# A change to a kernel

A Trainium2 kernel in raw Bass. Each change is traced through the code before it is run; then its result is given, and at the end why.

## The inputs

From the reference program:

~~~python
kernel_name = 'mk_audio_tower_d1_tok_audfeat1024_r4_1b0c00'
~~~

The reference program's inputs, by name, type and shape:

~~~text
x: float32 [16, 375, 256]
L0_tok_W: float32 [256, 768]
L0_tok_b: float32 [256]
L0_attn_Wi: float32 [768, 256]
L0_attn_conv_w: float32 [384, 1, 4]
L0_attn_conv_b: float32 [384]
L0_attn_Wg: float32 [768, 384]
L0_attn_bg: float32 [768]
L0_attn_forget_base: float32 [384]
L0_attn_Wo: float32 [256, 384]
L0_ffn_w1: float32 [1024, 256]
L0_ffn_b1: float32 [1024]
L0_ffn_w2: float32 [256, 1024]
L0_ffn_b2: float32 [256]
~~~

## The kernel

This version passes the check below. Parts that the changes do not touch are left out, as marked.

~~~python
from contextlib import ExitStack
import concourse.bass as bass
from concourse import mybir
ALU = mybir.AluOpType
ACT = mybir.ActivationFunctionType
F32 = mybir.dt.float32
F32R = mybir.dt.float32r
P = 128
NSEQ = 16
T_IN = 375
DIM = 256
SHIFTS = (0, 3, 6)
T = T_IN - SHIFTS[-1]
TP = T + 1
TT = 123
NT = T // TT
KX = DIM // P
HID = 384
KH = HID // P
FF = 1024
KF = FF // P
PART = ((0, 5), (5, 8))
LAST_PART = ((0, 3), (3, 6), (6, 8))
TAPS = 4
NJ = len(SHIFTS) * KX
LN_EPS = 1e-5
BETA_EPS = 1e-6
GATE_C = -8.0
S_CONVW, S_CONVB, S_BG, S_BASE, S_B1 = 0, 12, 15, 21, 24
S_COLS = 32
SP_STEPS = 20
BANK_FG = (7, 0, 1, 5, 6, 4)
BANK_T2 = (2, 3)
BANK_TOK = (7, 0, 1)
BANK_E = (5, 6, 4, 2, 3, 1, 5, 6)
BANK_T1 = (7, 0)
BANK_T1_FIRST = (5, 6)
BANK_E_NEXT_LAST = (7, 0, 1, 2, 3, 5, 6, 4)
BANK_ATT_LAST = (7, 0, 1)
BANK_T2_LAST = (7, 0)
BANK_FFN_LAST = (7, 0, 4)
BANK_U = (7, 0, 1)
BANK_GATE = (2, 3, 4)
BANK_ATT = (5, 6, 4)
BANK_FFN = 2
def need(eng, sem, value):
    if isinstance(value, int) and value <= 0:
        return
    eng.wait_ge(sem, value)
def parts(n):
    return LAST_PART if at(n, NSEQ - 1) else PART
def e_banks(n):
    return BANK_E_NEXT_LAST if at(n, NSEQ - 2) else BANK_E
def at(i, k):
    return isinstance(i, int) and i == k
def tower(nc, xT, wtokT, wiT, wgT, woT, w1T, w2T, params, rows, out):
    with ExitStack() as ctx:
        def sb(name, shape, dt=F32):
            return ctx.enter_context(nc.sbuf_tensor(name, shape, dt))
        def sem(name):
            return ctx.enter_context(nc.semaphore(name))
        ps = ctx.enter_context(nc.psum_tensor("ps", [P, 8, 512], F32))
        tok_wh, tok_wl = sb("tok_wh", [P, NJ, DIM], F32R), sb("tok_wl", [P, NJ, DIM], F32R)
        wi_h, wi_l = sb("wi_h", [P, KX, 2 * HID], F32R), sb("wi_l", [P, KX, 2 * HID], F32R)
        wg_h, wg_l = sb("wg_h", [P, KH, 2 * HID], F32R), sb("wg_l", [P, KH, 2 * HID], F32R)
# ... lines 66 to 69 left out
        par = sb("par", [P, S_COLS])
        row = sb("row", [P, 2, DIM])
        alpha1 = sb("alpha1", [P, KF])
        alpha2 = sb("alpha2", [P, DIM])
# ... lines 74 to 85 left out
        ffn_s = sb("ffn_s", [P, NT, DIM])
        xn1, xn2 = sb("xn1", [P, NT, DIM]), sb("xn2", [P, NT, DIM])
# ... lines 88 to 94 left out
        uc = sb("uc", [P, KH, T])
# ... lines 96 to 100 left out
        beta = sb("beta", [P, KH, T])
        state = sb("state", [P, KH, T])
        y_h, y_l = sb("y_h", [P, KH, T], F32R), sb("y_l", [P, KH, T], F32R)
        g = sb("g", [P, KF, T])
        stage_c = g[:, :, :].rearrange("p a b -> p (a b)")[:, 0:KH * 2 * HID]
# ... lines 106 to 110 left out
        out_stored = [sem("out_stored0"), sem("out_stored1")]
        consts_ready, ident_zero, ident_ready, pads_ready = (
            sem("consts_ready"), sem("ident_zero"), sem("ident_ready"), sem("pads_ready"))
        w_hi, w_lo = sem("w_hi"), sem("w_lo")
        sp_step, sp_exp = sem("sp_step"), sem("sp_exp")
        sign_part, signs_ready = sem("sign_part"), sem("signs_ready")
        folded = sem("folded")
        abs_ready, alpha_sum, alpha_ready = sem("abs_ready"), sem("alpha_sum"), sem("alpha_ready")
        x_hi, x_split = sem("x_hi"), sem("x_split")
        tok_done, h_ready = sem("tok_done"), sem("h_ready")
# ... lines 121 to 123 left out
        xn1_ready, t1_done, xa_hi, xa_lo = sem("xn1_ready"), sem("t1_done"), sem("xa_hi"), sem("xa_lo")
        gi_done = sem("gi_done")
        tap0_ready, taps, u_hi, u_lo = sem("tap0_ready"), sem("taps"), sem("u_hi"), sem("u_lo")
        gate_ready = sem("gate_ready")
        fg_done, tanh_ready = sem("fg_done"), sem("tanh_ready")
        decay_ready, sq_ready, ln_ready, beta_ready = (
            sem("decay_ready"), sem("sq_ready"), sem("ln_ready"), sem("beta_ready"))
        v_ready, xt_ready, scanned, y_ready, y_hi, y_lo = (
            sem("v_ready"), sem("xt_ready"), sem("scanned"), sem("y_ready"), sem("y_hi"), sem("y_lo"))
        att_done, h2_ready = sem("att_done"), sem("h2_ready")
        xn2_ready, t2_done, xb_hi, xb_lo = sem("xn2_ready"), sem("t2_done"), sem("xb_hi"), sem("xb_lo")
        ff1_done, g_ready, g_hi, g_lo = sem("ff1_done"), sem("g_ready"), sem("g_hi"), sem("g_lo")
        ffn_done, ffn_scaled, outb_ready, out_ready = (
            sem("ffn_done"), sem("ffn_scaled"), sem("outb_ready"), sem("out_ready"))
        def raw(a):
            return a.bitcast(F32)
        def steps(eng, body):
# ... lines 141 to 144 left out
                body(2 * pair + 1, 1)
            for i in (NSEQ - 2, NSEQ - 1):
                body(i, i % 2)
        def exists(i):
            return not isinstance(i, int) or 0 <= i < NSEQ
        block = ctx.enter_context(nc.Block())
        @block.sync
        def _(sp_eng):
            def load(n, p):
                need(sp_eng, x_split, n - 1)
                sp_eng.dma_start(x_raw[:, p], xT[n]).then_inc(in_x[p], 16)
            def store(n, p):
                need(sp_eng, out_ready, n + 1)
                sp_eng.dma_start(out[n], outb[0:TT, p]).then_inc(out_stored[p], 16)
            def store_tiles(n, p):
                for t in range(NT):
# ... lines 161 to 163 left out
            for k in (0, 1):
                cols = slice(k * NJ // 2 * DIM, (k + 1) * NJ // 2 * DIM)
                sp_eng.dma_start(stage_a[:, cols], wtokT[:, cols]).then_inc(in_tok[k], 16)
            sp_eng.dma_start(stage_b[:, 0:KX * 2 * HID], wiT).then_inc(in_wi, 16)
            load(1, 1)
            sp_eng.dma_start(stage_c[:, :], wgT).then_inc(in_wg, 16)
            sp_eng.wait_ge(w_hi, 2)
            sp_eng.wait_ge(w_lo, 2)
            sp_eng.dma_start(stage_a[:, :], w1T).then_inc(in_w1, 16)
            sp_eng.wait_ge(w_hi, 4)
            sp_eng.wait_ge(w_lo, 3 + KH)
            sp_eng.dma_start(stage_c[:, 0:KH * DIM], woT).then_inc(in_wo, 16)
            sp_eng.dma_start(stage_b[:, :], w2T).then_inc(in_w2, 16)
            def body(i, p):
                if exists(i + 2):
                    load(i + 2, p)
                if exists(i - 1):
                    store(i - 1, 1 - p)
            steps(sp_eng, body)
            store_tiles(NSEQ - 1, (NSEQ - 1) % 2)
            sp_eng.wait_ge(out_stored[0], 16 * (NSEQ // 2))
            sp_eng.wait_ge(out_stored[1], 16 * (NSEQ // 2 - 1 + NT))
        @block.gpsimd
        def _(pool):
# ... lines 188 to 197 left out
            def split_x(n, p):
                pool.wait_ge(x_hi, n + 1)
                hi, lo = (x1_h, x1_l) if at(n, 1) else (x_h[:, :, :], x_l[:, :, :])
                pool.tensor_tensor(lo, x_raw[:, p], raw(hi), ALU.subtract).then_inc(x_split, 1)
            def rsqrt(n, which):
                pool.wait_ge(veps_ready[which], n + 1)
                pool.tensor_tensor(rstd[which][0:TT, :], var_eps[which][0:TT, :], mhalf[0:TT, :],
                                   ALU.pow).then_inc(rstd_ready[which], 1)
# ... lines 206 to 223 left out
            def body(i, p):
                if at(i, 1):
                    residual(0, 0)
                if exists(i + 1) and not at(i, 0):
                    rsqrt(i + 1, 0)
                if at(i, 1):
                    fold(1, stage_b, DIM)
                if exists(i + 2):
                    split_x(i + 2, p)
                if at(i, 0):
                    fold(0, stage_a, FF)
                else:
                    residual(i, p)
                if exists(i - 1):
                    finish(i - 1, 1 - p)
            def finish(n, p):
                pool.wait_ge(outb_ready, n + 1)
                pool.wait_ge(ffn_scaled, n + 1)
                pool.tensor_tensor(outb[0:TT, p], outb[0:TT, p], ffn_s[0:TT], ALU.add).then_inc(out_ready, 1)
            split_x(0, 0)
            split_x(1, 1)
            rsqrt(0, 0)
            rsqrt(1, 0)
            pool.wait_ge(tok_done, 6)
            for padded in (u_h, u_l):
                pool.memset(raw(padded[:, :, T:TP]), 0.0).then_inc(pads_ready, 1)
            pool.wait_ge(in_row, 16)
            steps(pool, body)
        @block.scalar
        def _(act):
            act.dma_start(par[:, :], params).then_inc(in_par, 16)
            act.dma_start(row[:, :, :], rows.partition_broadcast(P)).then_inc(in_row, 16)
            act.wait_ge(sp_step, 2)
            act.activation(sp[:, 2], sp[:, 1], ACT.Exp, scale=-1.0).then_inc(sp_exp, 1)
            def hi_part(dst, src, arrived):
                act.wait_ge(arrived, 16)
                act.activation(dst, src, ACT.Copy).then_inc(w_hi, 1)
            def magnitudes(k, stage):
                act.wait_ge(signs_ready, k + 1)
                act.activation(stage[:, :], stage[:, :], ACT.Abs).then_inc(abs_ready, 1)
            def x_part(n, p):
                act.wait_ge(in_x[p], 8 * (n - p) + 16)
                if not at(n, 1):
                    need(act, tok_done, 3 * n)
                dst = x1_h if at(n, 1) else x_h[:, :, :]
                act.activation(dst, x_raw[:, p], ACT.Copy).then_inc(x_hi, 1)
# ... lines 270 to 276 left out
            def xa_parts(n, banks):
                for c in range(KX):
                    act.wait_ge(t1_done, 2 * n + c + 1)
                    if c == 0:
                        need(act, gi_done, 6 * n)
                    act.activation(xa_h[:, c, 0:T], ps[:, banks[c], 0:T], ACT.Copy).then_inc(xa_hi, 1)
            def last_tap(n, chunks=range(KH)):
                for c in chunks:
                    act.wait_ge(gi_done, 6 * n + c + 1)
                    if c == 0:
                        need(act, v_ready, n)
                        need(act, u_lo, 3 * n)
                    act.activation(uc[:, c], ps[:, BANK_U[c], 0:T], ACT.Identity,
                                   scale=par[:, S_CONVW + TAPS * c + 3:S_CONVW + TAPS * c + 4],
                                   bias=par[:, S_CONVB + c:S_CONVB + c + 1]).then_inc(tap0_ready, 1)
            def gate_gelu(n, p):
                for c in range(KH):
                    act.wait_ge(gi_done, 6 * n + KH + c + 1)
                    if c == 0:
                        need(act, y_ready, n - 1)
                    act.activation(gate[:, p, c], ps[:, BANK_GATE[c], 0:T], ACT.Gelu).then_inc(gate_ready, 1)
            def u_parts(n):
                need(act, fg_done, 6 * n)
                for c in range(KH):
                    act.wait_ge(taps, 9 * n + 6 + c + 1)
                    act.activation(u_h[:, c, 0:T], uc[:, c], ACT.Copy).then_inc(u_hi, 1)
            def gates_tanh(n, ms=range(2 * KH)):
                for m in ms:
                    act.wait_ge(fg_done, 6 * n + m + 1)
                    if m == 0:
                        need(act, scanned, 3 * n)
                    if m == KH:
                        need(act, y_lo, n)
                    dst = decay[:, m] if m < KH else state[:, m - KH]
                    act.activation(dst, ps[:, BANK_FG[m], 0:T], ACT.Tanh, scale=0.5,
                                   bias=half_bg[:, m:m + 1]).then_inc(tanh_ready, 1)
            def xb_parts(n, banks=BANK_T2):
                for c in range(KX):
                    act.wait_ge(t2_done, 2 * n + c + 1)
                    if c == 0:
                        need(act, ff1_done, 8 * n)
                    act.activation(xb_h[:, c, 0:T], ps[:, banks[c], 0:T], ACT.Copy).then_inc(xb_hi, 1)
            def decays(n):
                act.preload_act_table_set("natural_log_exp_and_others")
                for c in range(KH):
                    if at(n, 0):
                        last_tap(1, [c])
                    act.wait_ge(tanh_ready, 6 * n + c + 1)
                    act.activation(decay[:, c], decay[:, c], ACT.Exp, scale=decay_c[:, c:c + 1],
                                   bias=decay_c[:, c:c + 1]).then_inc(decay_ready, 1)
                if at(n, NSEQ - 1):
                    xb_parts(n - 1)
                else:
                    act.wait_ge(decay_ready, 3 * n + 3)
                    need(act, xt_ready, n)
                    act.activation(beta[:, :, :], decay[:, :, :], ACT.Square).then_inc(sq_ready, 1)
                act.wait_ge(sq_ready, n + 1)
                act.activation(beta[:, :, :], beta[:, :, :], ACT.Ln, scale=-0.25,
                               bias=ln_bias[:, 0:1]).then_inc(ln_ready, 1)
                act.wait_ge(ln_ready, n + 1)
                act.activation(beta[:, :, :], beta[:, :, :], ACT.Exp, scale=0.5).then_inc(beta_ready, 1)
            def ffn_gelu(n, half, chunks=None):
                for c in chunks or range(*parts(n)[half]):
                    act.wait_ge(ff1_done, 8 * n + c + 1)
                    if c == parts(n)[half][0]:
                        need(act, g_lo, 2 * n if at(n, NSEQ - 1) else 2 * n - 1 + half)
                    act.activation(g[:, c], ps[:, e_banks(n)[c], 0:T], ACT.Gelu, scale=alpha1[:, c:c + 1],
                                   bias=par[:, S_B1 + c:S_B1 + c + 1]).then_inc(g_ready, 1)
            def ffn_hi(n, half):
                a, b = parts(n)[half]
                act.wait_ge(g_ready, 8 * n + b)
                need(act, ffn_done, n)
                act.activation(g_h[:, a:b], g[:, a:b],
                               ACT.Copy).then_inc(g_hi, 1)
            def y_part_chunk(n, c):
                act.wait_ge(y_ready, n + 1 + c)
                if c == 0:
                    act.wait_ge(att_done, 3 * n)
                act.activation(y_h[:, c], state[:, c], ACT.Copy).then_inc(y_hi, 1)
            def y_part(n):
                act.wait_ge(y_ready, n + 1)
                need(act, att_done, 3 * n)
                act.activation(y_h[:, :, :], state[:, :, :], ACT.Copy).then_inc(y_hi, 1)
            act.wait_ge(in_par, 16)
            xa_parts(0, BANK_T1_FIRST)
            last_tap(0)
            gate_gelu(0, 0)
            xa_parts(1, BANK_T1_FIRST)
            u_parts(0)
            hi_part(wo_h[:, :, :].rearrange("p a b -> p (a b)"), stage_c[:, 0:KH * DIM], in_wo)
            def first(i, p):
                gates_tanh(0)
                act.wait_ge(sp_step, SP_STEPS)
                decays(0)
                u_parts(1)
                gate_gelu(1, 1)
                y_part(0)
                x_part(2, 0)
                magnitudes(0, stage_a)
            def last(i, p):
                n = NSEQ - 1
                gates_tanh(n, range(KH))
                decays(n)
                gates_tanh(n, range(KH, 2 * KH))
                ffn_gelu(n - 1, 0, range(0, 3))
                y_part_chunk(n, 0)
                ffn_gelu(n - 1, 0, range(3, 4))
# ... lines 384 to 389 left out
            def body(i, p):
                if at(i, 0):
                    return first(i, p)
                if at(i, NSEQ - 1):
                    return last(i, p)
                gates_tanh(i)
                if at(i, 1):
                    magnitudes(1, stage_b)
                    decays(i)
                    xb_parts(i - 1)
                    act.wait_ge(w_lo, 4 + KH)
                    act.wait_ge(alpha_ready, 1)
                else:
                    xb_parts(i - 1)
                    decays(i)
                ffn_gelu(i - 1, 0, range(0, 4))
                xa_parts(i + 1, BANK_T1)
                ffn_gelu(i - 1, 0, range(4, 5))
                ffn_hi(i - 1, 0)
                ffn_gelu(i - 1, 1)
                y_part(i)
                last_tap(i + 1)
                ffn_hi(i - 1, 1)
                gate_gelu(i + 1, 1 - p)
                if exists(i + 2):
                    x_part(i + 2, p)
                u_parts(i + 1)
# ... lines 417 to 423 left out
        def _(dve):
# ... lines 425 to 456 left out
            def lo_part(k, dst, src, hi):
                dve.wait_ge(w_hi, k)
                dve.tensor_tensor(dst, src, raw(hi), ALU.subtract).then_inc(w_lo, 1)
            def flat(a):
                return a[:, :, :].rearrange("p a b -> p (a b)")
# ... lines 462 to 465 left out
            def signs(k, dst, stage, arrived):
                dve.wait_ge(arrived, 16)
                dve.tensor_scalar(dst, stage, 0.0, None, ALU.is_lt).then_inc(sign_part, 1)
                dve.wait_ge(sign_part, k)
                dve.scalar_tensor_tensor(out=dst, in0=stage, scalar=0.0, in1=raw(dst), op0=ALU.is_gt,
                                         op1=ALU.subtract).then_inc(signs_ready, 1)
            def add_tok(n, p):
                for t in range(NT):
                    dve.wait_ge(tok_done, 3 * n + t + 1)
                    if t == 0:
                        need(dve, outb_ready, n - 1)
                    dve.tensor_tensor(h[0:TT, p, t], ps[0:TT, BANK_TOK[t], 0:DIM], row[0:TT, 0],
                                      ALU.add).then_inc(h_ready, 1)
                    dve.wait_ge(h_ready, 3 * n + t + 1)
                    dve.bn_stats(stats[0][0:TT, t], h[0:TT, p, t]).then_inc(bn_ready[0], 1)
            def moments(n, which):
                st, mo = stats[which][0:TT], moment[which]
                dve.wait_ge(bn_ready[which], 3 * n + 3)
                dve.tensor_tensor(mo[0:TT, :, 0:2], st[:, :, 1:3], st[:, :, 4:6], ALU.add).then_inc(sums_ready[which], 1)
                dve.tensor_tensor(mo[0:TT, :, 2], st[:, :, 1], st[:, :, 4], ALU.subtract).then_inc(sums_ready[which], 1)
                dve.wait_ge(sums_ready[which], 2 * n + 2)
                dve.tensor_scalar(mo[0:TT, :, 3], mo[0:TT, :, 1], 1.0 / DIM, LN_EPS, ALU.mult,
                                  ALU.add).then_inc(terms_ready[which], 1)
                dve.scalar_tensor_tensor(out=mo[0:TT, :, 4], in0=mo[0:TT, :, 2], scalar=0.25, in1=mo[0:TT, :, 2],
                                         op0=ALU.mult, op1=ALU.mult).then_inc(terms_ready[which], 1)
                dve.tensor_scalar(mean[which][0:TT, :], mo[0:TT, :, 0], 0.5, None, ALU.mult).then_inc(
                    terms_ready[which], 1)
                dve.wait_ge(terms_ready[which], 3 * n + 3)
                dve.tensor_tensor(var_eps[which][0:TT, :], mo[0:TT, :, 3], mo[0:TT, :, 4], ALU.add).then_inc(
                    veps_ready[which], 1)
            def norm(n, p, which, xn, ready, transposed):
                dve.wait_ge(rstd_ready[which], n + 1)
                need(dve, transposed, 2 * n)
                for t in range(NT):
                    dve.tensor_scalar(xn[0:TT, t], h[0:TT, p, t], mean[which][0:TT, t:t + 1],
                                      rstd[which][0:TT, t:t + 1], ALU.subtract, ALU.mult).then_inc(ready, 1)
            def xa_low(n, banks):
                for c in range(KX):
                    dve.wait_ge(xa_hi, 2 * n + c + 1)
                    dve.tensor_tensor(xa_l[:, c, 0:T], ps[:, banks[c], 0:T], raw(xa_h[:, c, 0:T]),
                                      ALU.subtract).then_inc(xa_lo, 1)
            def conv(n, delays):
                for d in delays:
                    for c in range(KH):
                        if d == 1:
                            dve.wait_ge(tap0_ready, 3 * n + c + 1)
                        else:
                            dve.wait_ge(taps, 9 * n + 3 * (d - 2) + c + 1)
                        w = S_CONVW + TAPS * c + 3 - d
                        dve.scalar_tensor_tensor(out=uc[:, c, d:T], in0=ps[:, BANK_U[c], 0:T - d],
                                                 scalar=par[:, w:w + 1], in1=uc[:, c, d:T],
                                                 op0=ALU.mult, op1=ALU.add).then_inc(taps, 1)
            def u_low(n):
                for c in range(KH):
                    dve.wait_ge(u_hi, 3 * n + c + 1)
                    dve.tensor_tensor(u_l[:, c, 0:T], uc[:, c], raw(u_h[:, c, 0:T]), ALU.subtract).then_inc(u_lo, 1)
            def input_term(n):
                dve.wait_ge(tanh_ready, 6 * n + 6)
                dve.scalar_tensor_tensor(out=state[:, :, :], in0=state[:, :, :], scalar=1.0, in1=uc[:, :, :],
                                         op0=ALU.add, op1=ALU.mult).then_inc(v_ready, 1)
            def xb_low(n, banks=BANK_T2):
                for c in range(KX):
                    dve.wait_ge(xb_hi, 2 * n + c + 1)
                    dve.tensor_tensor(xb_l[:, c, 0:T], ps[:, banks[c], 0:T], raw(xb_h[:, c, 0:T]),
                                      ALU.subtract).then_inc(xb_lo, 1)
            def scale_input(n):
                dve.wait_ge(v_ready, n + 1)
                dve.wait_ge(beta_ready, n + 1)
                dve.tensor_tensor(state[:, :, :], state[:, :, :], beta[:, :, :], ALU.mult).then_inc(xt_ready, 1)
            def recur(n):
                dve.wait_ge(xt_ready, n + 1)
                for c in range(KH):
                    dve.tensor_tensor_scan(state[:, c], decay[:, c], state[:, c], 0.0, ALU.mult,
                                           ALU.add).then_inc(scanned, 1)
            def gated(n, p):
                dve.wait_ge(scanned, 3 * n + 3)
                dve.wait_ge(gate_ready, 3 * n + 3)
                dve.tensor_tensor(state[:, :, :], state[:, :, :], gate[:, p], ALU.mult).then_inc(y_ready, 1)
            def y_low(n):
                dve.wait_ge(y_hi, n + 1)
                dve.tensor_tensor(y_l[:, :, :], state[:, :, :], raw(y_h[:, :, :]), ALU.subtract).then_inc(y_lo, 1)
            def ffn_low(n, half):
                a, b = parts(n)[half]
                dve.wait_ge(g_hi, 2 * n + half + 1)
                dve.tensor_tensor(g_l[:, a:b], g[:, a:b], raw(g_h[:, a:b]), ALU.subtract).then_inc(g_lo, 1)
            def add_att(n, p):
                banks = BANK_ATT_LAST if at(n, NSEQ - 1) else BANK_ATT
                for t in range(NT):
                    dve.wait_ge(att_done, 3 * n + t + 1)
                    dve.tensor_tensor(h[0:TT, p, t], h[0:TT, p, t], ps[0:TT, banks[t], 0:DIM],
                                      ALU.add).then_inc(h2_ready, 1)
                for t in range(NT):
                    dve.wait_ge(h2_ready, 3 * n + t + 1)
                    dve.bn_stats(stats[1][0:TT, t], h[0:TT, p, t]).then_inc(bn_ready[1], 1)
                moments(n, 1)
            def scale_ffn(n):
                dve.wait_ge(ffn_done, n + 1)
                need(dve, out_ready, n)
                prod = ps[0:TT, BANK_FFN:BANK_FFN + 2].rearrange("p b n -> p (b n)")
                for t in range(NT):
                    ins = dve.tensor_tensor(ffn_s[0:TT, t], prod[:, t * DIM:(t + 1) * DIM], alpha2[0:TT, :],
                                            ALU.mult)
                ins.then_inc(ffn_scaled, 1)
            def wg_low(k):
                cols = slice(k * 2 * HID, (k + 1) * 2 * HID)
                lo_part(4, wg_l[:, k], stage_c[:, cols], wg_h[:, k])
            dve.wait_ge(in_row, 16)
            add_tok(0, 0)
            moments(0, 0)
            norm(0, 0, 0, xn1, xn1_ready, t1_done)
            add_tok(1, 1)
            wg_low(0)
            xa_low(0, BANK_T1_FIRST)
            moments(1, 0)
            wg_low(1)
            norm(1, 1, 0, xn1, xn1_ready, t1_done)
            wg_low(2)
            conv(0, (1, 2, 3))
            u_low(0)
            xa_low(1, BANK_T1_FIRST)
            softplus()
            lo_part(5, flat(wo_l), stage_c[:, 0:KH * DIM], flat(wo_h))
            def first(i, p):
                signs(1, flat(w1_sign), stage_a[:, :], in_w1)
                input_term(0)
                conv(1, (1, 2, 3))
                scale_input(0)
                u_low(1)
                recur(0)
                gated(0, 0)
                y_low(0)
                signs(2, flat(w2_sign), stage_b[:, :], in_w2)
            def last(i, p):
# ... lines 599 to 622 left out
                def low_chunk(c):
                    dve.wait_ge(y_hi, n + 1 + c)
                    dve.tensor_tensor(y_l[:, c], state[:, c], raw(y_h[:, c]), ALU.subtract).then_inc(y_lo, 1)
# ... lines 626 to 638 left out
                low_chunk(1)
                low_chunk(2)
                ffn_low(n - 1, 0)
                ffn_low(n - 1, 1)
                add_att(n, p)
                norm(n, p, 1, xn2, xn2_ready, t2_done)
                scale_ffn(n - 1)
            def body(i, p):
                if at(i, 0):
                    return first(i, p)
                if at(i, NSEQ - 1):
                    return last(i, p)
                input_term(i)
                if at(i, 1):
                    add_att(0, 0)
                    norm(0, 0, 1, xn2, xn2_ready, t2_done)
                    dve.wait_ge(alpha_sum, 1)
                    dve.tensor_scalar(alpha1[:, :], ps[:, BANK_ATT[2], 0:2 * KF:2], 1.0 / DIM, None,
                                      ALU.mult).then_inc(alpha_ready, 1)
                xb_low(i - 1)
                add_tok(i + 1, 1 - p)
                moments(i + 1, 0)
                scale_input(i)
                norm(i + 1, 1 - p, 0, xn1, xn1_ready, t1_done)
                recur(i)
                xa_low(i + 1, BANK_T1)
                gated(i, p)
                ffn_low(i - 1, 0)
                y_low(i)
                conv(i + 1, (1,))
                ffn_low(i - 1, 1)
                conv(i + 1, (2, 3))
                u_low(i + 1)
                if at(i, 1):
                    dve.wait_ge(alpha_sum, 2)
                    dve.tensor_scalar(alpha2[:, :], ps[:, BANK_FFN + 1, 0:DIM], 1.0 / FF, None,
                                      ALU.mult).then_inc(alpha_ready, 1)
                add_att(i, p)
                norm(i, p, 1, xn2, xn2_ready, t2_done)
                scale_ffn(i - 1)
            steps(dve, body)
# ... lines 680 to 685 left out
            dve.wait_ge(out_ready, n)
            for t in range(NT):
                dve.wait_ge(ffn_done, n + 1 + t)
                dve.tensor_tensor(ffn_s[0:TT, t], ps[0:TT, BANK_FFN_LAST[t], 0:DIM], alpha2[0:TT, :],
                                  ALU.mult).then_inc(ffn_scaled, 1)
                dve.wait_ge(ffn_scaled, n + 1 + t)
                dve.tensor_tensor(outb[0:TT, p, t], outb[0:TT, p, t], ffn_s[0:TT, t], ALU.add).then_inc(out_ready, 1)
        @block.tensor
        def _(pe):
            def split_product(acc, pairs, first=True, last=True):
                for k, (a, b) in enumerate(pairs):
                    ins = pe.matmul(acc, a, b, start=(first and k == 0), stop=(last and k == len(pairs) - 1))
                return ins
            def A(n):
                pe.wait_ge(x_split, n + 1)
                xs = (x1_h, x1_l) if at(n, 1) else (x_h, x_l)
                for t in range(NT):
                    if at(n, 1):
                        pe.wait_ge(h_ready, t + 1)
                    else:
                        need(pe, tanh_ready, 6 * (n - 1) + t + 1)
                    for j in range(NJ):
                        if at(n, 0) and t == 0 and j % (NJ // 2) == 0:
                            pe.wait_ge(w_lo, 1 + 2 * j // NJ)
                        f0 = t * TT + SHIFTS[j // KX]
                        xh, xl = (x[:, j % KX, f0:f0 + TT] for x in xs)
                        ins = split_product(ps[0:TT, BANK_TOK[t], 0:DIM],
                                            [(xh, tok_wh[:, j]), (xh, tok_wl[:, j]), (xl, tok_wh[:, j])],
                                            j == 0, j == NJ - 1)
                    ins.then_inc(tok_done, 1)
            def transposes(n, xn, ready, banks, done):
                for t in range(NT):
                    pe.wait_ge(ready, 3 * n + t + 1)
                    for c in range(KX):
                        ins = pe.transpose(ps[:, banks[c], t * TT:(t + 1) * TT], xn[0:TT, t, c * P:(c + 1) * P],
                                           ident[0:TT, 0:TT])
                        if t == NT - 1:
                            ins.then_inc(done, 1)
            def B(n, prev):
                for m in range(2 * KH):
                    held = {2: 5, 3: 3, 4: 4, 5: 2}
                    if exists(prev) and m in held:
                        pe.wait_ge(g_ready, 8 * prev + held[m] + 1)
                    if at(n, 0) and m < KH:
                        pe.wait_ge(h_ready, NT + m + 1)
                    if at(n, 1) and m in (0, 1, 2, 5):
                        pe.wait_ge(tanh_ready, m + 1)
                    bank = BANK_U[m] if m < KH else BANK_GATE[m - KH]
                    f0 = HID + m * P if m < KH else (m - KH) * P
                    for k in range(KX):
                        wh, wl = wi_h[:, k, f0:f0 + P], wi_l[:, k, f0:f0 + P]
                        if m == 0:
                            pe.wait_ge(xa_lo, 2 * n + k + 1)
                        ins = split_product(ps[:, bank, 0:TP], [(wh, xa_h[:, k]), (wl, xa_h[:, k]), (wh, xa_l[:, k])],
                                            k == 0, k == KX - 1)
                    ins.then_inc(gi_done, 1)
            def C(n, ms=range(2 * KH)):
                for m in ms:
                    if at(n, 1):
                        if m == 2 * KH - 1:
                            pe.wait_ge(gate_ready, 6)
                    elif m >= KH:
                        need(pe, h2_ready, 3 * (n - 1) + (m - KH) + 1)
                    if at(n, 0) and m == KH:
                        pe.wait_ge(xa_lo, 4)
                    for k in range(KH):
                        wh, wl = wg_h[:, k, m * P:(m + 1) * P], wg_l[:, k, m * P:(m + 1) * P]
                        if m == 0:
                            pe.wait_ge(u_lo, 3 * n + k + 1)
                        ins = split_product(ps[:, BANK_FG[m], 0:TP], [(wh, u_h[:, k]), (wl, u_h[:, k]), (wh, u_l[:, k])],
                                            k == 0, k == KH - 1)
                    ins.then_inc(fg_done, 1)
            def D(n, prev):
                banks = BANK_ATT_LAST if at(n, NSEQ - 1) else BANK_ATT
                for t in range(NT):
                    if at(n, 0):
                        pe.wait_ge(tanh_ready, 6 + KH + t + 1)
                    elif at(n, NSEQ - 1):
                        pe.wait_ge(g_ready, 8 * prev + t + 1)
                    elif t < 2:
                        pe.wait_ge(g_ready, 8 * prev + 7 + t)
                    else:
                        pe.wait_ge(gate_ready, 3 * (n + 1) + 3)
                    for k in range(KH):
                        if t == 0 and (k == 0 or at(n, NSEQ - 1)):
                            pe.wait_ge(y_lo, n + 1 + k)
                        yh, yl = (y[:, k, t * TT:(t + 1) * TT] for y in (y_h, y_l))
                        ins = split_product(ps[0:TT, banks[t], 0:DIM],
                                            [(yh, wo_h[:, k]), (yh, wo_l[:, k]), (yl, wo_h[:, k])],
                                            k == 0, k == KH - 1)
                    ins.then_inc(att_done, 1)
            def E(n, half):
                for c in range(*parts(n)[half]):
                    if at(n, 0) and c == 2:
                        pe.wait_ge(alpha_ready, 1)
                    if at(n, NSEQ - 2):
                        held = {0: 1, 1: 2, 2: 3, 5: 4, 6: 5, 7: 6}
                        if c in held:
                            pe.wait_ge(tanh_ready, 6 * (n + 1) + held[c])
                    elif c < 3 and exists(n + 1):
                        pe.wait_ge(tanh_ready, 6 * (n + 1) + 4 + c)
                    if at(n, NSEQ - 1) and c == 3:
                        pe.wait_ge(ffn_scaled, n)
                    if c >= 6 and not at(n, NSEQ - 2):
                        pe.wait_ge(g_ready, 8 * n + c - 5)
                    for k in range(KX):
                        if c == 0:
                            pe.wait_ge(xb_lo, 2 * n + k + 1)
                        w = w1_sign[:, k, c * P:(c + 1) * P]
                        ins = split_product(ps[:, e_banks(n)[c], 0:TP], [(w, xb_h[:, k]), (w, xb_l[:, k])],
                                            k == 0, k == KX - 1)
                    ins.then_inc(ff1_done, 1)
            def ffn_pairs(t, a, b):
                return [(gp[:, c, t * TT:(t + 1) * TT], w2_sign[:, c]) for c in range(a, b) for gp in (g_h, g_l)]
            def F(n):
                if exists(n + 2):
                    pe.wait_ge(gate_ready, 3 * (n + 2) + 2)
                if at(n, 0):
                    pe.wait_ge(alpha_ready, 2)
                prod = ps[0:TT, BANK_FFN:BANK_FFN + 2].rearrange("p b n -> p (b n)")
                for t in range(NT):
                    for k, (a, b) in enumerate(parts(n)):
                        if t == 0:
                            pe.wait_ge(g_lo, 2 * n + k + 1)
                        ins = split_product(prod[:, t * DIM:(t + 1) * DIM], ffn_pairs(t, a, b), a == 0, b == KF)
                ins.then_inc(ffn_done, 1)
            def F_last(n):
                for k, (a, b) in enumerate(parts(n)):
                    pe.wait_ge(g_lo, 2 * n + k + 1)
                    for t in range(NT):
                        ins = split_product(ps[0:TT, BANK_FFN_LAST[t], 0:DIM], ffn_pairs(t, a, b), a == 0, b == KF)
                        if b == KF:
                            ins.then_inc(ffn_done, 1)
            A(0)
            A(1)
            pe.wait_ge(ident_ready, 1)
            transposes(0, xn1, xn1_ready, BANK_T1_FIRST, t1_done)
            pe.wait_ge(w_lo, 3)
            pe.wait_ge(pads_ready, 4)
            B(0, -1)
            transposes(1, xn1, xn1_ready, BANK_T1_FIRST, t1_done)
            pe.wait_ge(w_lo, 3 + KH)
            pe.wait_ge(pads_ready, 6)
            def body(i, p):
                if at(i, 0):
                    C(0)
                    B(1, -1)
                    return
                if at(i, NSEQ - 1):
                    C(i, range(KH))
                    pe.wait_ge(ffn_scaled, i - 1)
                    transposes(i - 1, xn2, xn2_ready, BANK_T2, t2_done)
                    C(i, range(KH, 2 * KH))
                    E(i - 1, 0)
                    E(i - 1, 1)
                    D(i, i - 1)
                    F(i - 1)
                    return
                C(i)
                if at(i, 1):
                    pe.wait_ge(w_lo, 4 + KH)
                    D(0, -1)
                    A(2)
                    pe.wait_ge(consts_ready, 3)
                    pe.wait_ge(folded, 1)
                    pe.wait_ge(h2_ready, 3)
                    for c in range(KF):
                        ins = pe.matmul(ps[:, BANK_ATT[2], 2 * c:2 * c + 2], stage_a[:, c * P:(c + 1) * P],
                                        ones[:, 0:2], start=True, stop=True)
                    ins.then_inc(alpha_sum, 1)
                    transposes(0, xn2, xn2_ready, BANK_T2, t2_done)
                else:
                    pe.wait_ge(ffn_scaled, i - 1)
                    transposes(i - 1, xn2, xn2_ready, BANK_T2, t2_done)
                    A(i + 1)
                E(i - 1, 0)
                transposes(i + 1, xn1, xn1_ready, BANK_T1, t1_done)
                E(i - 1, 1)
                B(i + 1, i - 1)
                if at(i, 1):
                    pe.wait_ge(folded, 4)
                    pe.wait_ge(gate_ready, 3 * (i + 1) + 2)
                    pe.matmul(ps[:, BANK_FFN + 1, 0:DIM], ones[:, :], stage_b[:, 0:DIM], start=True,
                              stop=True).then_inc(alpha_sum, 1)
                D(i, i - 1)
                F(i - 1)
# ... lines 872 to 880 left out
def kernel(x, L0_tok_W, L0_tok_b, L0_attn_Wi, L0_attn_conv_w, L0_attn_conv_b, L0_attn_Wg, L0_attn_bg,
# ... lines 882 to 885 left out
    def cols(v):
        return np.asarray(v).reshape(-1, P).T
# ... lines 888 to 901 left out
    args = [nc.dram_tensor(name, a.shape, F32, kind="ExternalInput").ap() for name, a in arrays.items()]
    out = nc.dram_tensor("out", (NSEQ, T, DIM), F32, kind="ExternalOutput").ap()
# ... lines 904 to 907 left out
~~~

## The check

Each version is built for the chip and then run in the instruction-level simulator with its race detector on. The run must end, and the outputs must be finite and agree with the reference within bounds. A version can fail by a data race, a semaphore race, a deadlock, NaN or inf, wrong values, a read of memory that it has not written, or a refusal by the build. The simulator fills memory that was never written with NaN and refuses most reads of bytes that still belong to an earlier tile.

## Change 1, to the kernel above

~~~diff
--- before.py
+++ after.py
@@ -35,10 +35,12 @@
 BANK_E = (5, 6, 4, 2, 3, 1, 5, 6)
 BANK_T1 = (7, 0)
 BANK_T1_FIRST = (5, 6)
+BANK_T1_SECOND = (2, 3)
 BANK_E_NEXT_LAST = (7, 0, 1, 2, 3, 5, 6, 4)
 BANK_ATT_LAST = (7, 0, 1)
 BANK_T2_LAST = (7, 0)
-BANK_FFN_LAST = (7, 0, 4)
+BANK_E_LAST = (6, 4, 1, 2, 3, 5, 6, 4)
+BANK_FFN_LAST = {-2: (2, 3, 5), -1: (7, 0, 1)}
 BANK_U = (7, 0, 1)
 BANK_GATE = (2, 3, 4)
 BANK_ATT = (5, 6, 4)
@@ -50,7 +52,7 @@
 def parts(n):
     return LAST_PART if at(n, NSEQ - 1) else PART
 def e_banks(n):
-    return BANK_E_NEXT_LAST if at(n, NSEQ - 2) else BANK_E
+    return BANK_E_NEXT_LAST if at(n, NSEQ - 2) else BANK_E_LAST if at(n, NSEQ - 1) else BANK_E
 def at(i, k):
     return isinstance(i, int) and i == k
 def tower(nc, xT, wtokT, wiT, wgT, woT, w1T, w2T, params, rows, out):
@@ -111,7 +113,7 @@
         out_stored = [sem("out_stored0"), sem("out_stored1")]
         consts_ready, ident_zero, ident_ready, pads_ready = (
             sem("consts_ready"), sem("ident_zero"), sem("ident_ready"), sem("pads_ready"))
-        w_hi, w_lo = sem("w_hi"), sem("w_lo")
+        w_hi, w_lo, wg_lo = sem("w_hi"), sem("w_lo"), sem("wg_lo")
         sp_step, sp_exp = sem("sp_step"), sem("sp_exp")
         sign_part, signs_ready = sem("sign_part"), sem("signs_ready")
         folded = sem("folded")
@@ -145,6 +147,10 @@
                 body(2 * pair + 1, 1)
             for i in (NSEQ - 2, NSEQ - 1):
                 body(i, i % 2)
+        def ffn_tile(n, t):
+            if at(n, NSEQ - 2) or at(n, NSEQ - 1):
+                return ps[0:TT, BANK_FFN_LAST[n - NSEQ][t], 0:DIM]
+            return ps[0:TT, BANK_FFN:BANK_FFN + 2].rearrange("p b n -> p (b n)")[:, t * DIM:(t + 1) * DIM]
         def exists(i):
             return not isinstance(i, int) or 0 <= i < NSEQ
         block = ctx.enter_context(nc.Block())
@@ -171,7 +177,8 @@
             sp_eng.wait_ge(w_lo, 2)
             sp_eng.dma_start(stage_a[:, :], w1T).then_inc(in_w1, 16)
             sp_eng.wait_ge(w_hi, 4)
-            sp_eng.wait_ge(w_lo, 3 + KH)
+            sp_eng.wait_ge(w_lo, 3)
+            sp_eng.wait_ge(wg_lo, KH)
             sp_eng.dma_start(stage_c[:, 0:KH * DIM], woT).then_inc(in_wo, 16)
             sp_eng.dma_start(stage_b[:, :], w2T).then_inc(in_w2, 16)
             def body(i, p):
@@ -240,13 +247,20 @@
                 pool.wait_ge(outb_ready, n + 1)
                 pool.wait_ge(ffn_scaled, n + 1)
                 pool.tensor_tensor(outb[0:TT, p], outb[0:TT, p], ffn_s[0:TT], ALU.add).then_inc(out_ready, 1)
+            def wg_low(k):
+                pool.wait_ge(w_hi, 4)
+                pool.tensor_tensor(wg_l[:, k], stage_c[:, k * 2 * HID:(k + 1) * 2 * HID], raw(wg_h[:, k]),
+                                   ALU.subtract).then_inc(wg_lo, 1)
             split_x(0, 0)
             split_x(1, 1)
+            wg_low(0)
             rsqrt(0, 0)
-            rsqrt(1, 0)
+            wg_low(1)
+            wg_low(2)
             pool.wait_ge(tok_done, 6)
             for padded in (u_h, u_l):
                 pool.memset(raw(padded[:, :, T:TP]), 0.0).then_inc(pads_ready, 1)
+            rsqrt(1, 0)
             pool.wait_ge(in_row, 16)
             steps(pool, body)
         @block.scalar
@@ -298,7 +312,7 @@
             def u_parts(n):
                 need(act, fg_done, 6 * n)
                 for c in range(KH):
-                    act.wait_ge(taps, 9 * n + 6 + c + 1)
+                    act.wait_ge(taps, 9 * n + 3 * (c + 1) if at(n, 0) or at(n, 1) else 9 * n + 6 + c + 1)
                     act.activation(u_h[:, c, 0:T], uc[:, c], ACT.Copy).then_inc(u_hi, 1)
             def gates_tanh(n, ms=range(2 * KH)):
                 for m in ms:
@@ -324,6 +338,8 @@
                     act.wait_ge(tanh_ready, 6 * n + c + 1)
                     act.activation(decay[:, c], decay[:, c], ACT.Exp, scale=decay_c[:, c:c + 1],
                                    bias=decay_c[:, c:c + 1]).then_inc(decay_ready, 1)
+                if at(n, 0):
+                    u_parts(1)
                 if at(n, NSEQ - 1):
                     xb_parts(n - 1)
                 else:
@@ -361,14 +377,14 @@
             xa_parts(0, BANK_T1_FIRST)
             last_tap(0)
             gate_gelu(0, 0)
-            xa_parts(1, BANK_T1_FIRST)
             u_parts(0)
             hi_part(wo_h[:, :, :].rearrange("p a b -> p (a b)"), stage_c[:, 0:KH * DIM], in_wo)
             def first(i, p):
-                gates_tanh(0)
+                gates_tanh(0, range(KH))
+                xa_parts(1, BANK_T1_SECOND)
+                gates_tanh(0, range(KH, 2 * KH))
                 act.wait_ge(sp_step, SP_STEPS)
                 decays(0)
-                u_parts(1)
                 gate_gelu(1, 1)
                 y_part(0)
                 x_part(2, 0)
@@ -377,6 +393,7 @@
                 n = NSEQ - 1
                 gates_tanh(n, range(KH))
                 decays(n)
+                act.preload_act_table_set("gelu_and_others")
                 gates_tanh(n, range(KH, 2 * KH))
                 ffn_gelu(n - 1, 0, range(0, 3))
                 y_part_chunk(n, 0)
@@ -397,7 +414,7 @@
                     magnitudes(1, stage_b)
                     decays(i)
                     xb_parts(i - 1)
-                    act.wait_ge(w_lo, 4 + KH)
+                    act.wait_ge(w_lo, 4)
                     act.wait_ge(alpha_ready, 1)
                 else:
                     xb_parts(i - 1)
@@ -405,8 +422,9 @@
                 ffn_gelu(i - 1, 0, range(0, 4))
                 xa_parts(i + 1, BANK_T1)
                 ffn_gelu(i - 1, 0, range(4, 5))
+                ffn_gelu(i - 1, 1, range(5, 6))
                 ffn_hi(i - 1, 0)
-                ffn_gelu(i - 1, 1)
+                ffn_gelu(i - 1, 1, range(6, 8))
                 y_part(i)
                 last_tap(i + 1)
                 ffn_hi(i - 1, 1)
@@ -511,10 +529,20 @@
                             dve.wait_ge(tap0_ready, 3 * n + c + 1)
                         else:
                             dve.wait_ge(taps, 9 * n + 3 * (d - 2) + c + 1)
-                        w = S_CONVW + TAPS * c + 3 - d
-                        dve.scalar_tensor_tensor(out=uc[:, c, d:T], in0=ps[:, BANK_U[c], 0:T - d],
-                                                 scalar=par[:, w:w + 1], in1=uc[:, c, d:T],
-                                                 op0=ALU.mult, op1=ALU.add).then_inc(taps, 1)
+                        tap(c, d)
+            def tap(c, d):
+                w = S_CONVW + TAPS * c + 3 - d
+                dve.scalar_tensor_tensor(out=uc[:, c, d:T], in0=ps[:, BANK_U[c], 0:T - d],
+                                         scalar=par[:, w:w + 1], in1=uc[:, c, d:T],
+                                         op0=ALU.mult, op1=ALU.add).then_inc(taps, 1)
+            def conv_by_chunk(n):
+                for c in range(KH):
+                    for d in range(1, TAPS):
+                        if d == 1:
+                            dve.wait_ge(tap0_ready, 3 * n + c + 1)
+                        else:
+                            dve.wait_ge(taps, 9 * n + 3 * c + d - 1)
+                        tap(c, d)
             def u_low(n):
                 for c in range(KH):
                     dve.wait_ge(u_hi, 3 * n + c + 1)
@@ -528,10 +556,13 @@
                     dve.wait_ge(xb_hi, 2 * n + c + 1)
                     dve.tensor_tensor(xb_l[:, c, 0:T], ps[:, banks[c], 0:T], raw(xb_h[:, c, 0:T]),
                                       ALU.subtract).then_inc(xb_lo, 1)
-            def scale_input(n):
-                dve.wait_ge(v_ready, n + 1)
-                dve.wait_ge(beta_ready, n + 1)
-                dve.tensor_tensor(state[:, :, :], state[:, :, :], beta[:, :, :], ALU.mult).then_inc(xt_ready, 1)
+            def scale_input(n, a=0, b=KH):
+                if a == 0:
+                    dve.wait_ge(v_ready, n + 1)
+                    dve.wait_ge(beta_ready, n + 1)
+                ins = dve.tensor_tensor(state[:, a:b], state[:, a:b], beta[:, a:b], ALU.mult)
+                if b == KH:
+                    ins.then_inc(xt_ready, 1)
             def recur(n):
                 dve.wait_ge(xt_ready, n + 1)
                 for c in range(KH):
@@ -561,36 +592,28 @@
             def scale_ffn(n):
                 dve.wait_ge(ffn_done, n + 1)
                 need(dve, out_ready, n)
-                prod = ps[0:TT, BANK_FFN:BANK_FFN + 2].rearrange("p b n -> p (b n)")
-                for t in range(NT):
-                    ins = dve.tensor_tensor(ffn_s[0:TT, t], prod[:, t * DIM:(t + 1) * DIM], alpha2[0:TT, :],
-                                            ALU.mult)
+                for t in range(NT):
+                    ins = dve.tensor_tensor(ffn_s[0:TT, t], ffn_tile(n, t), alpha2[0:TT, :], ALU.mult)
                 ins.then_inc(ffn_scaled, 1)
-            def wg_low(k):
-                cols = slice(k * 2 * HID, (k + 1) * 2 * HID)
-                lo_part(4, wg_l[:, k], stage_c[:, cols], wg_h[:, k])
             dve.wait_ge(in_row, 16)
             add_tok(0, 0)
             moments(0, 0)
             norm(0, 0, 0, xn1, xn1_ready, t1_done)
             add_tok(1, 1)
-            wg_low(0)
             xa_low(0, BANK_T1_FIRST)
             moments(1, 0)
-            wg_low(1)
+            conv_by_chunk(0)
+            u_low(0)
             norm(1, 1, 0, xn1, xn1_ready, t1_done)
-            wg_low(2)
-            conv(0, (1, 2, 3))
-            u_low(0)
-            xa_low(1, BANK_T1_FIRST)
             softplus()
             lo_part(5, flat(wo_l), stage_c[:, 0:KH * DIM], flat(wo_h))
             def first(i, p):
+                xa_low(1, BANK_T1_SECOND)
                 signs(1, flat(w1_sign), stage_a[:, :], in_w1)
                 input_term(0)
-                conv(1, (1, 2, 3))
+                conv_by_chunk(1)
+                u_low(1)
                 scale_input(0)
-                u_low(1)
                 recur(0)
                 gated(0, 0)
                 y_low(0)
@@ -639,8 +662,8 @@
                 low_chunk(1)
                 low_chunk(2)
                 ffn_low(n - 1, 0)
+                add_att(n, p)
                 ffn_low(n - 1, 1)
-                add_att(n, p)
                 norm(n, p, 1, xn2, xn2_ready, t2_done)
                 scale_ffn(n - 1)
             def body(i, p):
@@ -652,14 +675,19 @@
                 if at(i, 1):
                     add_att(0, 0)
                     norm(0, 0, 1, xn2, xn2_ready, t2_done)
+                    dve.wait_ge(xn2_ready, NT)
+                    add_tok(2, 0)
+                    xb_low(0)
                     dve.wait_ge(alpha_sum, 1)
                     dve.tensor_scalar(alpha1[:, :], ps[:, BANK_ATT[2], 0:2 * KF:2], 1.0 / DIM, None,
                                       ALU.mult).then_inc(alpha_ready, 1)
-                xb_low(i - 1)
-                add_tok(i + 1, 1 - p)
+                else:
+                    xb_low(i - 1)
+                    add_tok(i + 1, 1 - p)
                 moments(i + 1, 0)
-                scale_input(i)
+                scale_input(i, 0, 2)
                 norm(i + 1, 1 - p, 0, xn1, xn1_ready, t1_done)
+                scale_input(i, 2, 3)
                 recur(i)
                 xa_low(i + 1, BANK_T1)
                 gated(i, p)
@@ -668,11 +696,11 @@
                 conv(i + 1, (1,))
                 ffn_low(i - 1, 1)
                 conv(i + 1, (2, 3))
-                u_low(i + 1)
                 if at(i, 1):
                     dve.wait_ge(alpha_sum, 2)
                     dve.tensor_scalar(alpha2[:, :], ps[:, BANK_FFN + 1, 0:DIM], 1.0 / FF, None,
                                       ALU.mult).then_inc(alpha_ready, 1)
+                u_low(i + 1)
                 add_att(i, p)
                 norm(i, p, 1, xn2, xn2_ready, t2_done)
                 scale_ffn(i - 1)
@@ -686,7 +714,7 @@
             dve.wait_ge(out_ready, n)
             for t in range(NT):
                 dve.wait_ge(ffn_done, n + 1 + t)
-                dve.tensor_tensor(ffn_s[0:TT, t], ps[0:TT, BANK_FFN_LAST[t], 0:DIM], alpha2[0:TT, :],
+                dve.tensor_tensor(ffn_s[0:TT, t], ffn_tile(n, t), alpha2[0:TT, :],
                                   ALU.mult).then_inc(ffn_scaled, 1)
                 dve.wait_ge(ffn_scaled, n + 1 + t)
                 dve.tensor_tensor(outb[0:TT, p, t], outb[0:TT, p, t], ffn_s[0:TT, t], ALU.add).then_inc(out_ready, 1)
@@ -744,10 +772,10 @@
                     if at(n, 1):
                         if m == 2 * KH - 1:
                             pe.wait_ge(gate_ready, 6)
-                    elif m >= KH:
+                    elif m >= KH and not at(n, 0):
                         need(pe, h2_ready, 3 * (n - 1) + (m - KH) + 1)
                     if at(n, 0) and m == KH:
-                        pe.wait_ge(xa_lo, 4)
+                        pe.wait_ge(xa_lo, 2)
                     for k in range(KH):
                         wh, wl = wg_h[:, k, m * P:(m + 1) * P], wg_l[:, k, m * P:(m + 1) * P]
                         if m == 0:
@@ -802,19 +830,20 @@
                     pe.wait_ge(gate_ready, 3 * (n + 2) + 2)
                 if at(n, 0):
                     pe.wait_ge(alpha_ready, 2)
-                prod = ps[0:TT, BANK_FFN:BANK_FFN + 2].rearrange("p b n -> p (b n)")
                 for t in range(NT):
                     for k, (a, b) in enumerate(parts(n)):
                         if t == 0:
                             pe.wait_ge(g_lo, 2 * n + k + 1)
-                        ins = split_product(prod[:, t * DIM:(t + 1) * DIM], ffn_pairs(t, a, b), a == 0, b == KF)
+                        ins = split_product(ffn_tile(n, t), ffn_pairs(t, a, b), a == 0, b == KF)
                 ins.then_inc(ffn_done, 1)
             def F_last(n):
                 for k, (a, b) in enumerate(parts(n)):
                     pe.wait_ge(g_lo, 2 * n + k + 1)
                     for t in range(NT):
-                        ins = split_product(ps[0:TT, BANK_FFN_LAST[t], 0:DIM], ffn_pairs(t, a, b), a == 0, b == KF)
-                        if b == KF:
+                        if at(n, NSEQ - 2) and k == 0 and t == 2:
+                            pe.wait_ge(g_ready, 8 * n + 6)
+                        ins = split_product(ffn_tile(n, t), ffn_pairs(t, a, b), a == 0, b == KF)
+                        if b == KF and (t == NT - 1 or at(n, NSEQ - 1)):
                             ins.then_inc(ffn_done, 1)
             A(0)
             A(1)
@@ -823,12 +852,14 @@
             pe.wait_ge(w_lo, 3)
             pe.wait_ge(pads_ready, 4)
             B(0, -1)
-            transposes(1, xn1, xn1_ready, BANK_T1_FIRST, t1_done)
-            pe.wait_ge(w_lo, 3 + KH)
+            pe.wait_ge(wg_lo, KH)
             pe.wait_ge(pads_ready, 6)
             def body(i, p):
                 if at(i, 0):
-                    C(0)
+                    C(0, range(KH))
+                    pe.wait_ge(gate_ready, 2)
+                    transposes(1, xn1, xn1_ready, BANK_T1_SECOND, t1_done)
+                    C(0, range(KH, 2 * KH))
                     B(1, -1)
                     return
                 if at(i, NSEQ - 1):
@@ -839,13 +870,14 @@
                     E(i - 1, 0)
                     E(i - 1, 1)
                     D(i, i - 1)
-                    F(i - 1)
+                    F_last(i - 1)
                     return
                 C(i)
                 if at(i, 1):
-                    pe.wait_ge(w_lo, 4 + KH)
+                    pe.wait_ge(w_lo, 4)
                     D(0, -1)
                     A(2)
+                    transposes(0, xn2, xn2_ready, BANK_T2, t2_done)
                     pe.wait_ge(consts_ready, 3)
                     pe.wait_ge(folded, 1)
                     pe.wait_ge(h2_ready, 3)
@@ -853,7 +885,6 @@
                         ins = pe.matmul(ps[:, BANK_ATT[2], 2 * c:2 * c + 2], stage_a[:, c * P:(c + 1) * P],
                                         ones[:, 0:2], start=True, stop=True)
                     ins.then_inc(alpha_sum, 1)
-                    transposes(0, xn2, xn2_ready, BANK_T2, t2_done)
                 else:
                     pe.wait_ge(ffn_scaled, i - 1)
                     transposes(i - 1, xn2, xn2_ready, BANK_T2, t2_done)
~~~

### Trace

1. Hunks in order.
- Constants: `BANK_T1_SECOND = (2, 3)`, `BANK_E_LAST`, and `BANK_FFN_LAST` becomes a dict. `e_banks` takes a third case.
- `wg_lo` is a new semaphore; `ffn_tile` is a new PSUM view.
- SP: the `woT` load waits on `w_lo` 3 and `wg_lo` 3.
- Pool: `wg_low` arrives; `rsqrt(1, 0)` moves behind the pad memsets.
- ACT: new `taps` counts, `u_parts(1)` inside `decays(0)`, `xa_parts(1)` between the tanh halves, a table preload, the `w_lo` 4 wait, and gelu chunk 5 ahead of `ffn_hi`.
- DVE: `conv_by_chunk`, split `scale_input`, `ffn_tile` reads, reordered prologue, `first`, `last` and body 1; `u_low` goes behind alpha2.
- PE: split C(0), transposes(1) into banks 2 and 3, earlier transposes(0, xn2), `F_last(14)`.

2. Semaphore counts. `wg_low` gave `w_lo` three of its increments, so the old 3+KH = 6 becomes `w_lo` 3 plus `wg_lo` 3, and the old 4+KH = 7 becomes 4 (`lo_part(5, ...)` for wo). Every printed wait is adjusted. PE waits `pe.wait_ge(wg_lo, KH)` before C(0), the first reader of `wg_l`. SP overwrites `stage_c` only after `wg_lo` 3, so Pool's reads are over. `stage_c` is part of `g`; the first gelu into `g` follows `act.wait_ge(w_lo, 4)`. Counts agree.

3. Is Pool's operation legal, and can its position deadlock? It reads and writes SBUF only, with the subtract and F32R output that `split_x` uses. It waits `w_hi` 4. The printed ACT tail from `xa_parts(0, ...)` on holds only the wo `hi_part`, so the wg part comes earlier, in left-out lines, and does not need `rsqrt(0, 0)`. `rsqrt(1, 0)` now follows `tok_done` 6, which `moments(1, 0)` needs anyway. No cycle.

4. DVE prologue. Can norm(1), now behind `u_low(0)`, block it? `u_low(0)` needs `u_hi`, ACT's `u_parts(0)`, which needs B(0) and the taps. PE issues B(0) before transposes(1), and C(0) m=0..2 needs nothing of norm(1). ACT no longer runs `xa_parts(1)` before `u_parts(0)`. The chain runs forward.

5. `conv_by_chunk(n)`: tap d = 2 or 3 of chunk c waits `9 * n + 3 * c + d - 1`. For n=0, c=1: d=2 waits 4 and d=3 waits 5, after three taps of chunk 0 and one or two of chunk 1. Correct. `u_parts` waits 3, 6, 9 for n=0 and 12, 15, 18 for n=1, matching the order. For n=2 `conv` is tap-major and the count stays 18+6+c+1. Both match their producers.

6. Banks around transposes(1). C(0) m=0 takes bank 7 after `u_lo` 1, which follows `u_hi` 1 and `taps` 3. Banks 0 and 1 follow `u_lo` 3. Banks 2 and 3 held gate(0) chunks 0 and 1, released by `pe.wait_ge(gate_ready, 2)`. C(0) m=3, 4 use banks 5 and 6, last read by `xa_low(0)`: the wait `xa_lo` 2 suffices now that transposes(1) left those banks. Does m=5 on bank 4 race gelu chunk 2? ACT issued `gate_gelu(0, 0)` before `u_parts(0)`, and the Trainium skill (PSUM page) calls ScalarE's queue strict FIFO, so `u_lo` 1 covers it.

7. B(1) writes bank 2 at m=3 and bank 3 at m=4. Have `xa_parts(1)` and `xa_low(1)` read them? B(1) m=0 waits `xa_lo` 3 then 4, each raised after both readers of its chunk. `xa_h` is rewritten only after `gi_done` 6. Closed.

8. `decays(0)` with `u_parts(1)` inside: it waits `fg_done` 6, so `u_h` is free, and taps up to 18. DVE's `first` runs `input_term(0)`, which needs `tanh_ready` 6, issued earlier by ACT, then the taps, which need `last_tap(1)`, issued in the loop just above. `u_low(1)` then precedes `scale_input(0)`, whose `beta_ready` comes from ACT later. No circular wait.

9. Body 1. `add_tok(2, 0)` overwrites `h[:, 0]` that `norm(0, 0, 1)` reads; `dve.wait_ge(xn2_ready, NT)` orders that, and `outb_ready` 1 stays for `residual`, whose body is left out. PE: D(0), A(2), transposes(0) into banks 2 and 3, released by C(1)'s `gate_ready` 6, then the alpha matmul in bank 4 after `h2_ready` 3. DVE's `xb_low(0)` needs `xb_parts(0)`, which ACT issues before its own `alpha_ready` wait. That alpha matmul does not need `xb_lo`. No deadlock. E(0) c=5 on bank 1 follows transposes(2), whose `xn1_ready` comes after `add_tok(2)`.

10. alpha2 before `u_low(2)`: `alpha_sum` 2 needs B(2), `folded` 4 and `gate_ready` 8. ACT's `gate_gelu(2)` precedes `u_parts(2)` and does not need `u_lo` 9. Safe on the printed lines.

11. Split `scale_input`: the part 0..1 carries no increment; `xt_ready` rides on part 2. VectorE is strict FIFO (the same PSUM page), so the later completion covers the earlier instruction: its write of `state` before `recur` and its read of `beta` before the next Square. The part 2..3 skips waits already made for 0..1.

12. Chunk 5's gelu ahead of `ffn_hi(n, 0)`: for n=5 it waits `ff1_done` 46 and `g_lo` 10. E's c=5 on PE needs transposes and `xn1`, not `g_hi`. `ffn_hi` still waits `g_ready` 45, met by 46. The chunk range 6..7 keeps its order.

13. F_last(14): banks 2, 3, 5 were E(14) chunks 3, 4, 5. `g_lo` 29 implies `g_ready` 117, so chunks 3 and 4 are read; t=2 waits `8 * n + 6` = 118, so chunk 5 is read. Each tile owns a bank, so interleaved groups do not clear each other's bits. One increment makes `ffn_done` 15; `scale_ffn(14)` reads `ffn_tile(14, t)`, index 14-16 = -2. DVE's `add_att(15)` ahead of `ffn_low(14, 1)` needs D(15), which PE issues before F_last.

14. E(15) banks 6, 4, 1, 2, 3, 5, 6, 4. Banks 6 and 4 were E(14) chunks 6 and 7, read before `g_lo` 30. Bank 1 was att tile 2, read by `add_att(15)`, which precedes the norm feeding `xn2`, and c=0 waits `xb_lo` 31. Banks 2, 3, 5 follow `ffn_scaled` 15 at c=3. c=6 waits `g_ready` 121 and c=7 waits 122, the earlier users of banks 6 and 4. F_last(15) uses 7, 0, 1: the first two were T2_LAST, read by `xb_lo` 32; bank 1 was chunk 2, covered by `g_lo` 31 through `g_ready` 123. Three increments give `ffn_done` 16..18, matching the tail waits. The PE tail's order is left out.

15. The preload names a set that the Trainium skill's ScalarE page lists; whether that set holds Tanh, the skill does not say. The same page says a back-end pass puts a load before each activation that needs one, so values should hold.

16. No fault found. The riskiest new access is F_last(14) tile 2 in bank 5, closed by `pe.wait_ge(g_ready, 8 * n + 6)`; next is transposes(1) in banks 2 and 3, closed by `gate_ready` 2 and `xa_lo` 4. What remains open lies in left-out lines, `residual` and the tail among them. The forecast is a pass.

Verdict before the run: it passes the check (chance of passing: 86 in 100).

### Result

The version passed the check.

## Why change 1 passed

A near version failed with a data race:

~~~text
RaceCondition: Single-core race (core 0)
WRITE(h) without proper synchronization with prior op READ(h) which is DVE instruction #107, but this WRITE is only synchronized with DVE instructions through #106.
Prior Instruction I-1164 : DVE TensorScalarPtr wait:S[rstd2]>=1 out=[dt.float32@xn2_set:[[768, 123], [1, 256]]] in=[dt.float32@h_set:[[1536, 123], [1, 256]], dt.float32@mean1_set:[[3, 123], [1, 1]], dt.float32@rstd1_set:[[3, 123], [1, 1]]] op0=AluOpType.subtract reverse0=False op1=AluOpType.mult reverse1=False apply_transpose=False is_tensor_scalar_addr=False is_scalar_tensor_tensor=False is_tensor_tensor_scan=False negate_second_output=False  update:S[xn2_ready]++1
[cut]
~~~

From that version to this one:

~~~diff
--- before.py
+++ after.py
@@ -676,4 +676,5 @@
                     add_att(0, 0)
                     norm(0, 0, 1, xn2, xn2_ready, t2_done)
+                    dve.wait_ge(xn2_ready, NT)
                     add_tok(2, 0)
                     xb_low(0)
~~~

In body 1 the change moves `add_tok(2, 0)` ahead of `xb_low(0)`, directly behind `norm(0, 0, 1, ...)`. `norm` reads `h[0:TT, p, t]` with p = 0, and `add_tok(2, 0)` writes those same three tiles of `h`. The line that keeps this right is `dve.wait_ge(xn2_ready, NT)`: each of norm's three instructions raises `xn2_ready` when it completes, so 3 means all three reads are over.

The near version lacks only that line, and its message shows the gap. The write to `h` is ordered only through DVE instruction #106, while the read is #107. The instruction printed waits `S[rstd2]>=1`, reads `h_set` and updates `xn2_ready`; likely it is norm's first tile, and likely the write is that of `add_tok(2, 0)`, which the message does not name.

In the kernel before the change the same write stood behind `xb_low(0)`. That waits on `xb_hi`, raised after `t2_done`, which PE raises only after `xn2_ready` 3. The else branch keeps that order.

The deciding rule comes from the message and the one added line: a later compute write, even on the same engine, needs a semaphore path from the read or, on one engine, an explicit drain between the two. The Trainium skill (VectorE page) measures a same-engine read-after-write, not this write-after-read, so harm on a chip without the wait is not run.

The trace in hindsight. The forecast was right. Step 9 decided it: it named the overwrite of `h[:, 0]` and quoted `dve.wait_ge(xn2_ready, NT)`. It did not say that moving `xb_low(0)` behind `add_tok(2, 0)` removed the older protection, and step 16 ranked bank 5 in `F_last(14)` as riskier. 

The recount agrees: step 5's 4 and 5, step 12's 46, 10 and 45, step 13's 29, 117 and 118, step 14's 121 to 123.

Step 3's output dtype of `split_x`, step 9's `residual` and step 14's tail order rest on left-out lines. The pass settles these for the simulator, along with the preload of step 15; it says nothing of them on a chip.

To carry over. When a change moves a write ahead of an instruction whose wait had ordered it behind an earlier same-engine read of the buffer, trace the semaphore path from that read to the write again. If the moved instruction carried the only path, look for a direct wait on the reader's own completion count.
